# Prologue reordering over all five queues: inverse deviations of the last three batches moved from Pool to ScalarE and VectorE, statistics, tables, ReLU and x load rescheduled, extra TensorE fill matmuls

A Trainium2 kernel in raw Bass, reviewed for correctness before it was run.

## The reference

~~~python
import numpy as np
import jax
import jax.numpy as jnp
def _softmax(x, axis=-1):
    return jax.nn.softmax(x, axis=axis)
def _gelu(x):
    return jax.nn.gelu(x, approximate=True)
def _silu(x):
    return jax.nn.silu(x)
def _sigmoid(x):
    return jax.nn.sigmoid(x)
def _layernorm(x, axis=-1, eps=1e-05):
    m = jnp.mean(x, axis=axis, keepdims=True)
    v = jnp.var(x, axis=axis, keepdims=True)
    return (x - m) / jnp.sqrt(v + eps)
def _scatter_add(tgt, idx, src, axis=0):
    return tgt.at[idx].add(src)
def _segment_sum(src, seg, n):
    return jax.ops.segment_sum(src, seg, n)
kernel_name = 'mk_sandwich_d1_jaxref_r8_a56e11'
def setup_inputs(seed: int=0):
    np.random.seed(seed)
    _w = jnp.asarray
    def _L0_attn_setup():
        import jax, jax.numpy as jnp
        import numpy as np
        DIM = 128
        BATCH = 4
        SEQ = 512
        key = jax.random.key(seed)
        ks = jax.random.split(key, 5)
        s = 1.0 / np.sqrt(DIM)
        x = jax.random.normal(ks[0], (BATCH, SEQ, DIM), dtype=jnp.float32)
        W_in = jax.random.uniform(ks[1], (DIM, DIM), jnp.float32, -s, s)
        b_in = jax.random.uniform(ks[2], (DIM,), jnp.float32, -s, s)
        W_out = jax.random.uniform(ks[3], (DIM, DIM), jnp.float32, -s, s)
        b_out = jax.random.uniform(ks[4], (DIM,), jnp.float32, -s, s)
        decay = jnp.float32(0.25)
        mix = jnp.float32(0.5)
        return {'x': x, 'W_in': W_in, 'b_in': b_in, 'W_out': W_out, 'b_out': b_out, 'decay': decay, 'mix': mix}
    _L0_attn_in = _L0_attn_setup()
    def _L0_ffn_setup():
        import jax, jax.numpy as jnp
        import numpy as np
        E = 8
        TOPK = 2
        D = 128
        F = 512
        B, S = (2, 64)
        def _gmm(x, W, expert_onehot):
            return jnp.einsum('te,td,edf->tf', expert_onehot, x, W)
        key = jax.random.key(seed)
        k1, k2, k3, k4, k5 = jax.random.split(key, 5)
        scale_d = 1.0 / np.sqrt(D)
        scale_f = 1.0 / np.sqrt(F)
        return {'inputs': jax.random.normal(k1, (B, S, D), jnp.float32), 'gate_kernel': jax.random.normal(k2, (D, E), jnp.float32) * scale_d, 'w0': jax.random.normal(k3, (E, D, F), jnp.float32) * scale_d, 'w1': jax.random.normal(k4, (E, D, F), jnp.float32) * scale_d, 'wo': jax.random.normal(k5, (E, F, D), jnp.float32) * scale_f}
    _L0_ffn_in = _L0_ffn_setup()
    _d = {'L0_attn_x': _L0_attn_in['x'], 'L0_attn_W_in': _L0_attn_in['W_in'], 'L0_attn_b_in': _L0_attn_in['b_in'], 'L0_attn_W_out': _L0_attn_in['W_out'], 'L0_attn_b_out': _L0_attn_in['b_out'], 'L0_attn_decay': _L0_attn_in['decay'], 'L0_attn_mix': _L0_attn_in['mix'], 'L0_ffn_gate_kernel': _L0_ffn_in['gate_kernel'], 'L0_ffn_w0': _L0_ffn_in['w0'], 'L0_ffn_w1': _L0_ffn_in['w1'], 'L0_ffn_wo': _L0_ffn_in['wo']}
    _x0 = _d['L0_attn_x']
    _d['L0_attn_x'] = jax.random.normal(jax.random.fold_in(jax.random.key(seed), 1), (8, 512, 128), dtype=_x0.dtype)
    del _x0
    return _d
def reference(L0_attn_x, L0_attn_W_in, L0_attn_b_in, L0_attn_W_out, L0_attn_b_out, L0_attn_decay, L0_attn_mix, L0_ffn_gate_kernel, L0_ffn_w0, L0_ffn_w1, L0_ffn_wo):
    def _L0_attn_ref(x, W_in, b_in, W_out, b_out, decay, mix):
        import jax, jax.numpy as jnp
        import numpy as np
        DIM = 128
        BATCH = 4
        SEQ = 512
        shifted = jnp.pad(x, ((0, 0), (1, 0), (0, 0)))[:, :-1]
        inp = mix * x + (1.0 - mix) * shifted
        h = jax.nn.relu(jnp.einsum('bsd,ed->bse', inp, W_in) + b_in)
        def step(state, h_t):
            state = state * decay + h_t
            return (state, state)
        h_t_major = jnp.swapaxes(h, 0, 1)
        _, states = jax.lax.scan(step, jnp.zeros((x.shape[0], x.shape[2]), x.dtype), h_t_major)
        states = jnp.swapaxes(states, 0, 1)
        return jnp.einsum('bsd,ed->bse', states, W_out) + b_out
    def _L0_ffn_ref(inputs, gate_kernel, w0, w1, wo):
        import jax, jax.numpy as jnp
        import numpy as np
        E = 8
        TOPK = 2
        D = 128
        F = 512
        B, S = (2, 64)
        def _gmm(x, W, expert_onehot):
            return jnp.einsum('te,td,edf->tf', expert_onehot, x, W)
        dtype = inputs.dtype
        gate_logits = jnp.einsum('bsd,de->bse', inputs, gate_kernel)
        weights, selected_experts = jax.lax.top_k(gate_logits, TOPK)
        weights = jax.nn.softmax(weights.astype(jnp.float32), axis=-1).astype(dtype)
        inputs_2d = jnp.reshape(inputs, (-1, D))
        flat_sel = jnp.ravel(selected_experts)
        sort_idx = jnp.argsort(flat_sel)
        rep = jnp.repeat(inputs_2d, TOPK, axis=0)
        sorted_hidden = jnp.take(rep, sort_idx, axis=0)
        T = flat_sel.shape[0]
        group_sizes = jnp.zeros((E,), jnp.int32).at[flat_sel].add(1)
        expert_ids = jnp.repeat(jnp.arange(E), group_sizes, total_repeat_length=T)
        onehot = jax.nn.one_hot(expert_ids, E, dtype=dtype)
        layer_1 = _gmm(sorted_hidden, w0, onehot)
        layer_2 = _gmm(sorted_hidden, w1, onehot)
        intermediate = jax.nn.silu(layer_1) * layer_2
        layer_3 = _gmm(intermediate, wo, onehot)
        unsort = jnp.take(layer_3, jnp.argsort(sort_idx), axis=0)
        combined = unsort * jnp.ravel(weights)[:, None]
        out = jnp.sum(combined.reshape(-1, TOPK, D), axis=1)
        return out.reshape(inputs.shape).astype(dtype)
    x = L0_attn_x
    x = x + _layernorm(_L0_attn_ref(_layernorm(x, axis=-1), L0_attn_W_in, L0_attn_b_in, L0_attn_W_out, L0_attn_b_out, L0_attn_decay, L0_attn_mix), axis=-1)
    x = x + _layernorm(_L0_ffn_ref(_layernorm(x, axis=-1), L0_ffn_gate_kernel, L0_ffn_w0, L0_ffn_w1, L0_ffn_wo), axis=-1)
    return x
_drawn_inputs = setup_inputs
def setup_inputs(seed=0):
    import zlib
    import numpy as np
    out = dict(_drawn_inputs(seed))
    spreads = {}
    factors = {}
    for name, (base, spread) in spreads.items():
        noise = np.random.default_rng([zlib.crc32(name.encode()), seed]).standard_normal(out[name].shape)
        drawn = base * np.exp(spread * noise) if base else spread * noise
        out[name] = jnp.asarray(drawn.astype(out[name].dtype))
    for name, factor in factors.items():
        out[name] = (out[name] * factor).astype(out[name].dtype)
    return out
~~~

## The kernel before

This version passed the check below.

Parts that the change does not touch are left out, as marked.

~~~python
from contextlib import ExitStack
import concourse.bass as bass
from concourse import mybir
F32 = mybir.dt.float32
BF16 = mybir.dt.bfloat16
I32 = mybir.dt.int32
U32 = mybir.dt.uint32
ALU = mybir.AluOpType
ACT = mybir.ActivationFunctionType
AX = mybir.AxisListType
P = 128
B, S, D = 8, 512, 128
E, F, K = 8, 512, 2
T = B * S
G = S // P
FC = F // P
EPS = 1e-5
REGION = T + P
ROW = D + 3
TILES = T * K // P + E - 1
SPARE = TILES - T * K // P
NO_PAIR = 2 * K * T
WCOLS = E * F
W_CHUNKS = WCOLS // D
BIAS_ROWS = 96
STEP = 8
PHASES = B - 1
EARLY_GROUPS = 1
EARLY_TILES = STEP + 2 * EARLY_GROUPS - (E - 1)
FULL_TILES = STEP * (PHASES - 1)
LAST_TILES = TILES - FULL_TILES
FIRST_OLD_TILES = FULL_TILES + STEP
OLD_TILES = FULL_TILES + STEP + E - 1
CLASSES = 3
ROUNDS = range(PHASES - 1)
RING = 16
Y_SLOTS = 4
ROWS = 3
REST = 5
X_LOADS = 5
PAIRS = 4
ROOT2, ROOT3 = 3, 3
FIRST_IN_SLOTS = 3
TURNED_FROM = 4
SPARE_PHASE = 3
WIDE = D + E
Z_WIDE = E + D
X_ROW = D + E + D
RANK_AT, TOTAL_AT, EARLY_AT = G * E, 2 * G * E, 2 * G * E + E
GROUPS = ((0, 2), (2, 4), (4, 6), (6, 7), (7, 8))
SD_GROUPS = ((0, 2), (2, 4), (4, 6), (6, 7), (7, 8))
def sandwich_kernel(nc, x_in, x_turned_in, w_in_turned_in, b_in_in, w_out_in, b_out_in, decay_in, mix_in,
                    gate_in, w0_in, w1_in, wo_in, out):
    ctx = ExitStack()
    with ctx:
        def sb(name, shape, dt=F32):
            return ctx.enter_context(nc.sbuf_tensor("sb_" + name, shape, dt))
        def sem(name):
            return ctx.enter_context(nc.semaphore(name))
        def pair(name, shape, dt=F32):
            return [sb(f"{name}{n}", shape, dt) for n in range(2)]
        expert_rows = nc.dram_tensor("expert_rows", [E * REGION + SPARE * P, ROW], F32)
        pair_rows = nc.dram_tensor("pair_rows", [T * K, D], F32)
# ... lines 64 to 176 left out
        bank = [ctx.enter_context(nc.psum_tensor(f"bank{n}", [P, 512], F32)) for n in range(8)]
# ... lines 178 to 209 left out
        s_sent = [sem(f"rows_sent{n}") for n in range(ROWS)]
        rest = {n: sem("rest_" + n) for n in "stats mv sd rs mean".split()}
        s_early_sent = sem("early_rows_sent")
        s_spare, s_pads = sem("spare_rows"), sem("pads")
# ... lines 214 to 218 left out
        s_y_sent = [sem(f"y_sent{n}") for n in range(Y_SLOTS)]
        names_d = "out_end m stats mv sd rs nm normed normed_here normed_end out"
        d = {n: sem("d_" + n) for n in names_d.split()}
        s_pairs_in = [sem(f"pairs_in{n}") for n in range(len(GROUPS))]
# ... lines 223 to 229 left out
        EARLY_SENDS = 16 * K * EARLY_GROUPS
        def sent_by(b):
            return 16 * K * G * (b // ROWS + 1) - (EARLY_SENDS if b % ROWS == 1 else 0)
        def first_tile(p):
            return (0, EARLY_TILES)[p] if p < 2 else STEP * (p - 1)
        def tiles_of_phase(p):
            return range(first_tile(p), first_tile(p + 1) if p < PHASES else TILES)
# ... lines 237 to 250 left out
        def slots():
            for t in range(TILES + 5):
                yield t // STEP, t % STEP, t
        def is_tile(t):
            return 0 <= t < TILES
        def is_batch(b):
            return 0 <= b < B
        def batch_at(t, ahead):
            b, odd = divmod(t + ahead, STEP)
            return b + 1 if odd == 0 and FIRST_IN_SLOTS <= b + 1 < B else None
        block = ctx.enter_context(nc.Block())
        @block.sync
        def _(sp):
            tokens = x_in.rearrange("b (j p) d -> p (b j) d", p=P)
            def load_x(n, first, end):
                sp.dma_start(x[:, first * G:end * G, 0:D],
                             tokens[:, first * G:end * G]).then_inc(s_x[n], 16)
# ... lines 268 to 270 left out
                             ).then_inc(s_w_in[n], 16)
            def load_turned(n, first, end):
                sp.dma_start(x_turned[:, first * S:end * S],
                             x_turned_in[:, first * S:end * S]).then_inc(s_turned[n], 16)
            load_x(0, 0, 1)
            load_turned(0, 0, 1)
            sp.dma_start(gate_w[:, 0:E], gate_in).then_inc(s_gate_w, 16)
            load_x(1, 1, 2)
            load_turned(1, 1, 2)
            sp.wait_ge(s_gate_w, 16 * 2)
            load_x(2, 2, 3)
            load_turned(2, 2, 3)
            load_x(3, 3, 4)
            load_turned(3, 3, 4)
            load_turned(4, 4, B)
            load_w(0, w0_in)
            load_w(1, w1_in)
            load_x(4, 4, B)
            sp.dma_start(w_raw[:, 2 * WCOLS:].rearrange("p (e c n) -> p e c n", e=E, c=FC),
                         wo_in.rearrange("e (c p) n -> p e c n", p=P)).then_inc(s_w_in[2], 16)
            def first_row(t):
                return sp.value_load(tile_row_i[0:1, t:t + 1], min_val=0,
                                     max_val=E * REGION + (SPARE - 1) * P)
            def load_tile(t, first):
                sp.dma_start(taken_rows[:, t % RING, :],
                             expert_rows[bass.ds(first, P), :]).then_inc(s_rows_in[t % RING], 16)
            for p in range(PHASES + 1):
                if p == PHASES:
                    sp.wait_ge(a["count"], B)
                    for e in range(E):
                        first = sp.value_load(pad_start_i[0:1, e:e + 1], min_val=e * REGION,
                                              max_val=e * REGION + T)
                        sp.dma_start(expert_rows[bass.ds(first, P), :],
# ... lines 304 to 369 left out
        def _(pool):
# ... lines 371 to 376 left out
            pool.wait_ge(s_pool_step, 1)
            pool.affine_select(out=ident, in_=ident, compare_op=ALU.not_equal, fill=1.0,
                               base=0, pattern=[[-1, P]], channel_multiplier=1)
            pool.affine_select(out=wide[:, 0:D], in_=wide[:, 0:D], compare_op=ALU.not_equal,
                               fill=1.0 - 1.0 / D, base=0, pattern=[[-1, P]],
                               channel_multiplier=1)
            pool.affine_select(out=before_b[:], in_=before_b[:], compare_op=ALU.is_gt, fill=0.0,
                               base=0, pattern=[[1, P]], channel_multiplier=-1)
            pool.memset(pad_row[:, D:D + 1], float(NO_PAIR))
            pool.iota(expert_i[:], pattern=[[1, E]], base=0, channel_multiplier=0)
            pool.iota(token2_i[:].rearrange("p (b j) -> p b j", b=B),
                      pattern=[[K * S, B], [K, G]], base=0, channel_multiplier=K * G)
            pool.iota(tile_i[:], pattern=[[P, LAST_TILES]], base=0,
                      channel_multiplier=0).then_inc(s_pool_const, 1)
            def late_power(k, late, b, ready, variance, sd, rs):
                pool.wait_ge(*ready)
                pool.tensor_tensor(sd[:], variance, eps[:].broadcast_to([P, G]),
                                   ALU.add).then_inc(a[f"late{k}"], 1)
                pool.wait_ge(a[f"late{k}"], late + 1)
                pool.tensor_tensor(rs[:], sd[:], minus_half[:].broadcast_to([P, G]),
                                   ALU.pow).then_inc(a[f"late_rs{k}"], 1)
            def rest_power():
                pool.wait_ge(rest["mv"], 1)
                pool.tensor_tensor(rest_sd[:], rest_mv[:, :, 1],
                                   eps[:].broadcast_to([P, (B - REST) * G]),
                                   ALU.add).then_inc(rest["sd"], 1)
                pool.wait_ge(rest["sd"], 1)
                pool.tensor_tensor(rest_rs[:], rest_sd[:],
                                   minus_half[:].broadcast_to([P, (B - REST) * G]),
                                   ALU.pow).then_inc(rest["rs"], 1)
            def split_bias():
                pool.wait_ge(s_const, 1)
                pool.wait_ge(s_fold, 1)
                pool.tensor_copy(b_part[0][:], b_rows[:]).then_inc(s_split, 1)
                pool.wait_ge(s_split, 1)
                pool.tensor_tensor(b_rest[:], b_rows[:], b_part[0][:],
                                   ALU.subtract).then_inc(s_split, 1)
                pool.wait_ge(s_split, 2)
                pool.tensor_copy(b_part[1][:], b_rest[:]).then_inc(s_split, 1)
                pool.wait_ge(s_split, 3)
                pool.tensor_tensor(b_rest2[:], b_rest[:], b_part[1][:],
                                   ALU.subtract).then_inc(s_split, 1)
                pool.wait_ge(s_split, 4)
                pool.tensor_copy(b_part[2][:], b_rest2[:]).then_inc(s_split, 1)
                pool.wait_ge(s_split, 5)
# ... lines 422 to 463 left out
            def one_over_sd(g, first, end):
                pool.wait_ge(d["mv"], end)
                pool.tensor_tensor(
                    sd4[:, first * G:end * G], mv4[:, first * G:end * G, 1],
                    eps[:].broadcast_to([P, (end - first) * G]), ALU.add).then_inc(d["sd"], 1)
                pool.wait_ge(d["sd"], g + 1)
                pool.tensor_tensor(
                    rs4[:, first * G:end * G], sd4[:, first * G:end * G],
                    minus_half[:].broadcast_to([P, (end - first) * G]),
                    ALU.pow).then_inc(d["rs"], 1)
            split_bias()
            for b in (0, 1):
                for n in range(K * G):
                    send_row(b, n)
            for k, s, t in slots():
                a_slot(k, s, t)
                send_y(t - 4)
                if t == STEP:
                    rest_power()
                if t == FIRST_OLD_TILES + 9:
                    one_over_sd(0, *SD_GROUPS[0])
                elif t == FIRST_OLD_TILES + 11:
                    one_over_sd(1, *SD_GROUPS[1])
                elif t == FIRST_OLD_TILES + 13:
                    one_over_sd(2, *SD_GROUPS[2])
            one_over_sd(3, *SD_GROUPS[3])
        @block.scalar
        def _(act):
            act.dma_start(gate_w[:, E:], w_in_turned_in).then_inc(s_gate_w, 16)
            for to, of, s in ((mix, mix_in, s_mix), (decay, decay_in, s_small)):
                act.dma_start(to[:], of.rearrange("(o n) -> o n", o=1).broadcast_to(
                    [P, 1])).then_inc(s, 16)
            act.dma_start(b_col[:], b_out_in.rearrange("(p o) -> p o", o=1)).then_inc(s_small, 16)
            act.dma_start(w_out[:], w_out_in).then_inc(s_small, 16)
            act.dma_start(b_in[:], b_in_in.rearrange("(p o) -> p o", o=1)).then_inc(s_b_in, 16)
            act.wait_ge(s_const, 1)
            act.activation(unused[:], eps[:], ACT.Sqrt)
            def root1(b):
                act.wait_ge(a["mv1"], b + 1)
                act.activation(sd1[b][:], mv1[b][:, :, 1], ACT.Sqrt,
                               bias=eps[:]).then_inc(a["sd1"], 1)
            def folded_gates():
                act.wait_ge(s_gate_ps, 1)
                act.activation(wide[:, D:], p_gates, ACT.Copy).then_inc(s_gate_c, 1)
            def keep_z(b):
                act.wait_ge(a["z_ps"], 2 * b + 2)
                for h in range(2):
# ... lines 511 to 517 left out
                                          scale=D ** -0.5,
                                          accum_out=attn_square[b % 2][:, j:j + 1])
                last.then_inc(a["attn_square"], 1)
            def root2(b):
                act.wait_ge(a["attn_square"], b + 1)
                act.activation(sd2[b % 2][:], attn_square[b % 2][:], ACT.Sqrt,
                               bias=eps[:]).then_inc(a["sd2"], 1)
            def root3(b):
                act.wait_ge(a["mean_square"], b + 1)
                act.activation(sd3[b % 2][:], mean_square[b % 2][:], ACT.Sqrt,
                               bias=eps[:]).then_inc(a["sd3"], 1)
            def mean_of_x(b):
                act.wait_ge(a["mv1"], b + 1)
                act.activation(mean1[b][:], mv1[b][:, :, 0], ACT.Copy,
                               scale=-D ** -0.5).then_inc(a["mean1"], 1)
            def rest_means():
                act.wait_ge(rest["mv"], 1)
                act.activation(rest_mean[:], rest_mv[:, :, 0], ACT.Copy,
                               scale=-D ** -0.5).then_inc(rest["mean"], 1)
            def squares(b, first, end):
                if b < REST:
                    means, at = mean1[b], 0
                else:
                    means, at = rest_mean, (b - REST) * G
                if first == 0:
                    act.wait_ge(a["x1"], b + 1)
                    act.wait_ge(*((a["mean1"], b + 1) if b < REST else (rest["mean"], 1)))
                    wait(act, a["mean_square"], b)
                    wait(act, a["late_rs3"], b - ROOT3 - 1)
                for j in range(first, end):
                    last = act.activation(square[:, j, :], x_tile(b, j), ACT.Square, scale=D ** -0.5,
                                          bias=means[:, at + j:at + j + 1],
                                          accum_out=mean_square[b % 2][:, j:j + 1])
                if end == G:
                    last.then_inc(a["mean_square"], 1)
            def scale_z(b, first, end):
                if b < REST:
                    rs, at = rs1[b], 0
                else:
                    rs, at = rest_rs, (b - REST) * G
                if first == 0:
                    act.wait_ge(*((a["rs1"], b + 1) if b < REST else (rest["rs"], 1)))
                    act.wait_ge(a["z_kept"], b - 1)
                for j in range(first, end):
                    last = act.activation(z_tile(b, j), z_tile(b, j), ACT.Copy,
                                          scale=rs[:, at + j:at + j + 1])
                if end == G:
                    last.then_inc(a["z_scaled"], 1)
            def shift(b):
                act.wait_ge(s_const, 2)
                act.wait_ge(a["turned_ps"], b - TURNED_FROM + 1)
                act.activation(shifted[b % 2][:, 1:S], p_turned[:, 0:S - 1], ACT.Copy,
                               scale=one_minus_mix[:]).then_inc(a["shifted"], 1)
            def relu(b):
                if b == 0:
                    act.wait_ge(s_b_in, 16)
                if b < TURNED_FROM:
                    act.wait_ge(a["hidden_ps"], b + 1)
                else:
                    act.wait_ge(a["mixed"], b - TURNED_FROM + 1)
                act.activation(hidden[b % 2], p_mixed[:] if b < TURNED_FROM else mixed[b % 2],
                               ACT.Relu, bias=b_in[:]).then_inc(a["hidden"], 1)
            def normalise3(b, first, end):
                n, to = b % 2, row[b % ROWS]
                if first == 0:
# ... lines 583 to 588 left out
                for j in range(first, end):
                    act.activation(to[:, j, 0:D], x_tile(b, j), ACT.Identity,
                                   scale=rs3[n][:, j:j + 1],
                                   bias=nm3[n][:, j:j + 1]).then_inc(a["xn2"], 1)
            def a_slot(t, part):
                to_scale, to_shift, to_relu = (
# ... lines 595 to 597 left out
                if part == 0:
                    if to_shift[0] is not None:
                        shift(to_shift[0])
                    if to_relu[0] is not None and to_relu[0] > FIRST_IN_SLOTS:
                        relu(to_relu[0])
                    if norm3_next is not None:
                        normalise3(norm3_next, 1, 2)
                    if to_scale[1] is not None:
                        scale_z(to_scale[1], 1, 2)
                    if squares_next is not None:
                        squares(squares_next, 2, 3)
                elif part == 1:
                    if norm3_next is not None:
                        normalise3(norm3_next, 2, 3)
                    if to_scale[2] is not None:
                        scale_z(to_scale[2], 2, 3)
# ... lines 614 to 636 left out
            chunks = {}
            def chunk_of(t):
                if not is_tile(t):
                    return
# ... lines 641 to 645 left out
                chunks[t] = act.value_load(tile_chunk_i[0:1, t:t + 1], min_val=0,
                                           max_val=(E - 1) * FC)
            def fetch_w0(t):
                if not is_tile(t):
                    return
# ... lines 651 to 672 left out
            def normalise4(g, b, first, end):
                if first == 0:
                    act.wait_ge(d["nm"], g + 1)
                for n in range(b * G + first, b * G + end):
                    last = act.activation(sums(n), sums(n), ACT.Identity,
                                          scale=rs4[:, n:n + 1], bias=nm4[:, n:n + 1])
                if end == G:
                    last.then_inc(d["normed"], 1)
            def root_last():
                last = slice((B - 1) * G, B * G)
                act.wait_ge(d["mv"], B)
                act.activation(sd4[:, last], mv4[:, last, 1], ACT.Sqrt,
                               bias=eps[:]).then_inc(d["sd"], 1)
            def normalise_last():
                act.wait_ge(d["nm"], len(SD_GROUPS))
                for n in range((B - 1) * G, (B - 1) * G + G // 2):
                    last = act.activation(sums(n), sums(n), ACT.Identity,
                                          scale=rs4[:, n:n + 1], bias=nm4[:, n:n + 1])
                last.then_inc(d["normed_end"], 1)
            root1(0)
            folded_gates()
            relu(0)
            root1(1)
            squares2(0)
            root2(0)
            relu(1)
            root1(2)
            mean_of_x(0)
            squares(0, 0, G)
            root3(0)
            normalise3(0, 0, G)
            keep_z(2)
            mean_of_x(1)
            squares2(1)
            root2(1)
            keep_z(3)
            relu(2)
            root1(3)
            squares(1, 0, G)
            root3(1)
            normalise3(1, 0, G)
            keep_z(4)
            keep_z(5)
            mean_of_x(2)
            squares2(2)
            root2(2)
            keep_z(6)
            relu(3)
            squares(2, 0, G)
            root3(2)
            keep_z(7)
            root1(4)
            mean_of_x(3)
            mean_of_x(4)
            act.activation(unused[:], eps[:], ACT.Silu)
            chunk_of(0)
            fetch_w0(0)
            for k, s, t in slots():
                first_part(t)
                if t == 0:
                    normalise3(2, 0, G)
                if t == STEP + 1:
                    rest_means()
                take_y(t - 4)
                tanh_of_gaps(t)
                a_slot(t, 0)
                chunk_of(t + 1)
                gate_curve(t - 1)
                fetch_w0(t + 1)
                a_slot(t, 1)
                a_slot(t, 2)
                if t == FIRST_OLD_TILES + 11:
                    normalise4(0, 0, 0, 2)
                elif t == FIRST_OLD_TILES + 12:
                    normalise4(0, 0, 2, G)
                elif t == FIRST_OLD_TILES + 13:
# ... lines 749 to 753 left out
            normalise4(2, 4, 0, G)
            act.activation(unused[:], eps[:], ACT.Sqrt)
            root_last()
            normalise_last()
        @block.vector
        def _(dve):
            dve.memset(eps[:], EPS)
            dve.memset(minus_half[:], -0.5)
            for n in range(2):
                dve.memset(shifted[n][:, 0:1], 0.0)
# ... lines 764 to 795 left out
            def decays():
                dve.tensor_scalar(decay_row[:].rearrange("p (j n) -> p j n", j=G),
                                  ones_f[:, None, :].broadcast_to([P, G, P]), decay[:], None,
                                  ALU.mult)
            def mean_var(k, b, mv, of):
                wait_apart(dve, a[f"stats{k}"], b + 1 - (ROOT2 if k == 2 else 0))
                n = b % len(mv)
                for j in range(G):
                    last = dve.bn_aggr(mv[n][:, j, :], of[n][:, j, :])
                last.then_inc(a[f"mv{k}"], 1)
            def inverse(k, b, root_last, sd, rs):
                n = b % len(rs)
                if b < root_last:
                    dve.wait_ge(a[f"sd{k}"], b + 1)
                    dve.reciprocal(rs[n][:], sd[n][:]).then_inc(a[f"rs{k}"], 1)
                    dve.wait_ge(a[f"rs{k}"], b + 1)
                else:
                    dve.wait_ge(a[f"late_rs{k}"], b - root_last + 1)
# ... lines 814 to 818 left out
            def scale_half(b, h):
                rs = rs1[b][:, 2 * h:2 * h + 2, None].broadcast_to([P, 2, D])
                if b < 2:
                    dve.wait_ge(a["z_ps"], 2 * b + h + 1)
                    of = z_of_half(b, h)[:, :, E:]
                else:
                    dve.wait_ge(a["z_kept"], b - 1)
                    of = rows_of_half(b, h)[:, :, WIDE:]
                dve.tensor_tensor(rows_of_half(b, h)[:, :, WIDE:], of, rs,
                                  ALU.mult).then_inc(a["zs"], 1)
            def scale_z(b):
                inverse(1, b, REST, sd1, rs1)
                scale_half(b, 0)
                scale_half(b, 1)
            def keep_logits(b):
                for h in range(2):
                    last = dve.tensor_copy(rows_of_half(b, h)[:, :, D:WIDE],
                                           z_of_half(b, h)[:, :, 0:E])
                last.then_inc(a["logits"], 1)
            def rest_sums(first, end):
                if first == 0:
                    dve.wait_ge(s_x[X_LOADS - 1], 16)
                for n in range(first, end):
                    last = dve.bn_stats(rest_stats[:, n, :], x[:, REST * G + n, 0:D])
                if end == (B - REST) * G:
                    last.then_inc(rest["stats"], 1)
            def rest_mean_var():
                dve.wait_ge(rest["stats"], 1)
                for n in range((B - REST) * G):
                    last = dve.bn_aggr(rest_mv[:, n, :], rest_stats[:, n, :])
                last.then_inc(rest["mv"], 1)
            def mix_rows(b):
                dve.wait_ge(a["shifted"], b - TURNED_FROM + 1)
                dve.scalar_tensor_tensor(out=mixed[b % 2], in0=p_turned[:], scalar=mix[:],
                                         in1=shifted[b % 2], op0=ALU.mult,
                                         op1=ALU.add).then_inc(a["mixed"], 1)
            def scan(b):
                dve.wait_ge(a["hidden"], b + 1)
                dve.tensor_tensor_scan(states[b % 2], decay_row[:], hidden[b % 2], 0.0, ALU.mult,
                                       ALU.add).then_inc(a["states"], 1)
            def sums2(b):
                wait_apart(dve, a["attn_ps"], b + 1)
                for j in range(G):
                    last = dve.bn_stats(stats2[b % 2][:, j, :], p_attn(b, j)[:, 0:D])
                last.then_inc(a["stats2"], 1)
            def residual(b):
                inverse(2, b, ROOT2, sd2, rs2)
                wait_logits(dve, b)
                for j in range(G):
# ... lines 868 to 871 left out
            def offset3(b):
                inverse(3, b, ROOT3, sd3, rs3)
                if b < REST:
                    means = mv1[b][:, :, 0]
                else:
                    means = rest_mv[:, (b - REST) * G:(b - REST + 1) * G, 0]
                wait(dve, a["xn2"], G * (b - 1))
                dve.scalar_tensor_tensor(out=nm3[b % 2][:], in0=means, scalar=-1.0,
# ... lines 880 to 894 left out
            def choose(b):
                n = b % 2
                dve.wait_ge(a["choice"], b + 1)
                dve.tensor_tensor(
                    onehot[n][:].rearrange("p k j e -> p k j e"),
                    expert_i[:, None, None, :].broadcast_to([P, K, G, E]),
                    choice8[n][:, :, 0:K].rearrange("p j k -> p k j")[:, :, :, None].broadcast_to(
                        [P, K, G, E]), ALU.is_equal).then_inc(a["onehot"], 1)
                dve.tensor_tensor(gap[n][:], top8[n][:, :, 1], top8[n][:, :, 0],
# ... lines 904 to 922 left out
            def put(b):
                n = b % 2
                dve.wait_ge(a["rank_ps"], b + 1)
                dve.tensor_tensor(
                    place4[n][:].rearrange("p k j e -> p k (j e)"),
                    onehot[n][:].rearrange("p k j e -> p k (j e)"),
                    p_rank[:, None, :].broadcast_to([P, K, G * E]),
                    ALU.mult).then_inc(a["place4"], 1)
                if b == 1:
# ... lines 932 to 995 left out
            def rows_of_tiles(p):
                n, tiles = len(tiles_of_phase(p)), tiles_of_phase(p)
                dve.wait_ge(s_b, done["skipped"])
                dve.scalar_tensor_tensor(
                    out=tile_row_i[:, tiles.start:tiles.stop], in0=tile_f[:, 0:n],
                    scalar=used[:, 0:1], in1=skipped[:, 0:n], op0=ALU.add,
                    op1=ALU.add).then_inc(s_table, 1)
            def use_tiles(p):
                taken_now = float(len(tiles_of_phase(p)) * P)
                done["clipped"] = signal(dve.tensor_scalar(clipped[:], ends[:], taken_now,
# ... lines 1006 to 1189 left out
            chunks = {}
            def chunk_of(t):
                if not is_tile(t):
                    return
# ... lines 1194 to 1248 left out
            def aggregate(b):
                dve.wait_ge(d["stats"], b + 1)
                for n in range(b * G, (b + 1) * G):
                    last = dve.bn_aggr(mv4[:, n, :], stats4[:, n, :])
                last.then_inc(d["mv"], 1)
            def offset(g):
                first, end = SD_GROUPS[g]
                dve.wait_ge(d["rs"], g + 1)
                dve.scalar_tensor_tensor(out=nm4[:, first * G:end * G],
                                         in0=mv4[:, first * G:end * G, 0], scalar=-1.0,
# ... lines 1259 to 1266 left out
            def one_over_last():
                last = slice((B - 1) * G, B * G)
                dve.wait_ge(d["sd"], len(SD_GROUPS))
                dve.reciprocal(rs4[:, last], sd4[:, last]).then_inc(d["rs"], 1)
            def add(b):
                dve.tensor_tensor(x[:, b * G:(b + 1) * G, 0:D], x[:, b * G:(b + 1) * G, 0:D],
# ... lines 1273 to 1279 left out
            def add_last(j):
                return dve.tensor_tensor(
                    x[:, (B - 1) * G + j:(B - 1) * G + j + 2, 0:D],
                    x[:, (B - 1) * G + j:(B - 1) * G + j + 2, 0:D],
                    half_of_pairs(B - 1, 0)[:, j:j + 2], ALU.add)
            def table_start(p):
                full_tiles(p)
                expert_ends(p)
                experts_past(p)
            def table_end(p):
                experts_of_tiles(p)
                rows_skipped(p)
                rows_of_tiles(p)
            def start1(b):
                sums1(b)
                mean_var(1, b, mv1, stats1)
            def start2(b):
                sums2(b)
                mean_var(2, b, mv2, stats2)
            constants()
            start1(0)
            bands()
            scale_z(0)
            keep_logits(0)
            bias_columns()
            decays()
            start1(1)
            folded_weights()
            scan(0)
            scale_z(1)
            keep_logits(1)
            start1(2)
            residual(0)
            top(0)
            choice(0)
            choose(0)
            offset3(0)
            put(0)
            tags(0)
            scan(1)
            start1(3)
            scale_z(2)
            residual(1)
            top(1)
            choice(1)
            choose(1)
            offset3(1)
            put(1)
            tags(1)
            scan(2)
            scale_z(3)
            table_start(0)
            table_end(0)
            use_tiles(0)
            residual(2)
            top(2)
            choice(2)
            choose(2)
            offset3(2)
            put(2)
            tags(2)
            start1(4)
            inverse(1, 4, REST, sd1, rs1)
            chunk_of(0)
            fetch_w1(0)
            for k, s, t in slots():
                if t == 0:
                    table_start(1)
                elif t == 1:
                    table_end(1)
                elif t == 2:
                    use_tiles(1)
                    table_start(2)
                elif t == 3:
                    table_end(2)
                elif t == 4:
                    use_tiles(2)
                if k in ROUNDS:
                    table_slot(k + 2, s, 0)
                    a_slot(t, 0)
                chunk_of(t + 1)
                times_gate_curve(t - 1)
                fetch_w1(t + 1)
                pairs_of_tiles(t)
                if k in ROUNDS:
                    table_slot(k + 2, s, 1)
                    a_slot(t, 1)
                if t in (STEP - 3, STEP - 2, STEP - 1):
                    rest_sums((t - STEP + 3) * G, (t - STEP + 4) * G)
                elif t == STEP:
                    rest_mean_var()
                if t == FIRST_OLD_TILES + 6:
                    sum_pairs(0, 0)
                    stats_of(0)
                elif t == FIRST_OLD_TILES + 7:
                    aggregate(0)
                    sum_pairs(0, 1)
                    stats_of(1)
                elif t == FIRST_OLD_TILES + 8:
                    aggregate(1)
                    sum_pairs(1, 2)
                    stats_of(2)
                elif t == FIRST_OLD_TILES + 9:
                    aggregate(2)
                    sum_pairs(1, 3)
                    stats_of(3)
# ... lines 1386 to 1428 left out
        def _(pe):
# ... lines 1430 to 1434 left out
            def fold_weights():
# ... lines 1436 to 1438 left out
                pe.matmul(p_b_wide, b_cols[:], fold, start=True,
                          stop=True).then_inc(s_fold_ps, 1)
            def times_folded(b):
                if b == 0:
                    pe.wait_ge(s_gate_c, 1)
# ... lines 1444 to 1459 left out
            def mix_and_turn(b):
                if b == 0:
                    pe.wait_ge(s_band, 2)
                else:
                    pe.wait_ge(a["hidden"], b)
                pe.matmul(p_mixed[:], zero_b[:], ones_b[0:1, None, :].broadcast_to([1, G, P]),
                          start=True, stop=False)
# ... lines 1467 to 1503 left out
            def ranks(b):
# ... lines 1505 to 1518 left out
                for j in range(G - 1):
                    pe.matmul(p_rank[:, (j + 1) * E:G * E], ones_b[:],
                              taken[n][:, j:j + 1, :].broadcast_to([P, G - 1 - j, E]),
                              start=False, stop=False)
                pe.matmul(p_rank, ones_b[0:1, :],
                          region_b[0:1, None, :].broadcast_to([1, G, E]), start=False,
                          stop=False)
                pe.matmul(p_rank, ones_b[:],
                          taken[n][:, G:G + 1, :].broadcast_to([P, G, E]), start=False,
                          stop=True).then_inc(a["rank_ps"], 1)
            def a_slot(t, part):
# ... lines 1530 to 1548 left out
            chunks = {}
            def chunk_of(t):
                if is_tile(t):
                    for p in range(PHASES + 1):
# ... lines 1553 to 1566 left out
            def last_layer(t):
# ... lines 1568 to 1572 left out
                elif t == 1:
                    pe.wait_ge(a["hidden"], TURNED_FROM)
                pe.wait_ge(c["gated"], t + 1)
                wait(pe, c["y"], t - 1)
# ... lines 1577 to 1581 left out
                last.then_inc(c["y_ps"], 1)
            def fill(bank, n):
                for _ in range(n):
                    pe.matmul(bank[:], ones_b[:], ones_b[:, None, :].broadcast_to([P, FC, P]),
                              start=True, stop=True)
            fill(bank[4], 9)
            pe.wait_ge(s_pool_const, 1)
            fold_gates()
            fill(bank[4], 1)
            times_folded(0)
            mix_and_turn(0)
            fold_weights()
            times_folded(1)
            times_w_out(0)
            mix_and_turn(1)
            times_folded(2)
            ranks(0)
            times_w_out(1)
            times_folded(3)
            mix_and_turn(2)
            times_folded(4)
            ranks(1)
            times_folded(5)
            times_w_out(2)
            times_folded(6)
            mix_and_turn(3)
            times_folded(7)
            ranks(2)
            pe.wait_ge(a["z_kept"], B - 2)
            fill(p_l1, 10)
            for k, s, t in slots():
                if is_tile(t - 1):
                    pe.wait_ge(c["xeT"], t)
                turn_tile(t)
                if t == 0:
                    fill(p_l1, 2)
                two_layers(t - 1)
                a_slot(t, 0)
                chunk_of(t)
                last_layer(t - 2)
                a_slot(t, 1)
_INS = ["L0_attn_x", "x_turned", "w_in_turned", "L0_attn_b_in", "L0_attn_W_out", "L0_attn_b_out",
        "L0_attn_decay", "L0_attn_mix", "L0_ffn_gate_kernel", "L0_ffn_w0", "L0_ffn_w1",
        "L0_ffn_wo"]
def kernel(**inputs):
# ... lines 1627 to 1635 left out
    for name in _INS:
        array = np.ascontiguousarray(laid[name]).reshape(np.shape(laid[name]) or (1,))
        arrays["in_" + name] = array
        args.append(nc.dram_tensor("in_" + name, array.shape, _mybir.dt.from_np(array.dtype),
                                   kind="ExternalInput").ap())
    out = nc.dram_tensor("out_dram", (B, S, D), F32, kind="ExternalOutput").ap()
# ... lines 1642 to 1645 left out
~~~

## The change

The change shortens the stretch before the tile loop and takes work out of its first slots. The statistics of batches 5 to 7 are now made in the prologue: VectorE runs `rest_sums` and `rest_mean_var`, ScalarE takes the root while the Sqrt table is still active, and VectorE takes the reciprocal in place of Pool's `pow`. `load_x(4, 4, B)` is issued ahead of the weights so that these statistics have their data, and `start1(1)`, `start1(4)`, `relu(3)` and table phase 1 move to where their engines have time. Extra `fill` matmuls keep TensorE busy while it would otherwise wait.

~~~diff
--- before.py
+++ after.py
@@ -282,11 +282,11 @@
             load_turned(2, 2, 3)
             load_x(3, 3, 4)
             load_turned(3, 3, 4)
             load_turned(4, 4, B)
+            load_x(4, 4, B)
             load_w(0, w0_in)
             load_w(1, w1_in)
-            load_x(4, 4, B)
             sp.dma_start(w_raw[:, 2 * WCOLS:].rearrange("p (e c n) -> p e c n", e=E, c=FC),
                          wo_in.rearrange("e (c p) n -> p e c n", p=P)).then_inc(s_w_in[2], 16)
             def first_row(t):
                 return sp.value_load(tile_row_i[0:1, t:t + 1], min_val=0,
@@ -394,17 +394,8 @@
                                    ALU.add).then_inc(a[f"late{k}"], 1)
                 pool.wait_ge(a[f"late{k}"], late + 1)
                 pool.tensor_tensor(rs[:], sd[:], minus_half[:].broadcast_to([P, G]),
                                    ALU.pow).then_inc(a[f"late_rs{k}"], 1)
-            def rest_power():
-                pool.wait_ge(rest["mv"], 1)
-                pool.tensor_tensor(rest_sd[:], rest_mv[:, :, 1],
-                                   eps[:].broadcast_to([P, (B - REST) * G]),
-                                   ALU.add).then_inc(rest["sd"], 1)
-                pool.wait_ge(rest["sd"], 1)
-                pool.tensor_tensor(rest_rs[:], rest_sd[:],
-                                   minus_half[:].broadcast_to([P, (B - REST) * G]),
-                                   ALU.pow).then_inc(rest["rs"], 1)
             def split_bias():
                 pool.wait_ge(s_const, 1)
                 pool.wait_ge(s_fold, 1)
                 pool.tensor_copy(b_part[0][:], b_rows[:]).then_inc(s_split, 1)
@@ -477,10 +468,8 @@
                     send_row(b, n)
             for k, s, t in slots():
                 a_slot(k, s, t)
                 send_y(t - 4)
-                if t == STEP:
-                    rest_power()
                 if t == FIRST_OLD_TILES + 9:
                     one_over_sd(0, *SD_GROUPS[0])
                 elif t == FIRST_OLD_TILES + 11:
                     one_over_sd(1, *SD_GROUPS[1])
@@ -529,8 +518,12 @@
             def mean_of_x(b):
                 act.wait_ge(a["mv1"], b + 1)
                 act.activation(mean1[b][:], mv1[b][:, :, 0], ACT.Copy,
                                scale=-D ** -0.5).then_inc(a["mean1"], 1)
+            def rest_root():
+                act.wait_ge(rest["mv"], 1)
+                act.activation(rest_sd[:], rest_mv[:, :, 1], ACT.Sqrt,
+                               bias=eps[:]).then_inc(rest["sd"], 1)
             def rest_means():
                 act.wait_ge(rest["mv"], 1)
                 act.activation(rest_mean[:], rest_mv[:, :, 0], ACT.Copy,
                                scale=-D ** -0.5).then_inc(rest["mean"], 1)
@@ -705,33 +698,35 @@
             mean_of_x(1)
             squares2(1)
             root2(1)
             keep_z(3)
+            mean_of_x(2)
+            mean_of_x(3)
             relu(2)
             root1(3)
             squares(1, 0, G)
             root3(1)
             normalise3(1, 0, G)
             keep_z(4)
             keep_z(5)
-            mean_of_x(2)
+            root1(4)
+            mean_of_x(4)
             squares2(2)
             root2(2)
             keep_z(6)
-            relu(3)
+            keep_z(7)
+            chunk_of(0)
+            fetch_w0(0)
+            rest_root()
             squares(2, 0, G)
             root3(2)
-            keep_z(7)
-            root1(4)
-            mean_of_x(3)
-            mean_of_x(4)
             act.activation(unused[:], eps[:], ACT.Silu)
-            chunk_of(0)
-            fetch_w0(0)
+            relu(3)
+            normalise3(2, 0, G // 2)
             for k, s, t in slots():
                 first_part(t)
                 if t == 0:
-                    normalise3(2, 0, G)
+                    normalise3(2, G // 2, G)
                 if t == STEP + 1:
                     rest_means()
                 take_y(t - 4)
                 tanh_of_gaps(t)
@@ -846,8 +841,11 @@
                 dve.wait_ge(rest["stats"], 1)
                 for n in range((B - REST) * G):
                     last = dve.bn_aggr(rest_mv[:, n, :], rest_stats[:, n, :])
                 last.then_inc(rest["mv"], 1)
+            def rest_inverse():
+                dve.wait_ge(rest["sd"], 1)
+                dve.reciprocal(rest_rs[:], rest_sd[:]).then_inc(rest["rs"], 1)
             def mix_rows(b):
                 dve.wait_ge(a["shifted"], b - TURNED_FROM + 1)
                 dve.scalar_tensor_tensor(out=mixed[b % 2], in0=p_turned[:], scalar=mix[:],
                                          in1=shifted[b % 2], op0=ALU.mult,
@@ -1302,11 +1300,11 @@
             scale_z(0)
             keep_logits(0)
             bias_columns()
             decays()
-            start1(1)
             folded_weights()
             scan(0)
+            start1(1)
             scale_z(1)
             keep_logits(1)
             start1(2)
             residual(0)
@@ -1322,34 +1320,35 @@
             residual(1)
             top(1)
             choice(1)
             choose(1)
+            start1(4)
             offset3(1)
             put(1)
             tags(1)
             scan(2)
             scale_z(3)
             table_start(0)
             table_end(0)
             use_tiles(0)
+            rest_sums(0, (B - REST) * G)
+            rest_mean_var()
+            inverse(1, 4, REST, sd1, rs1)
             residual(2)
             top(2)
             choice(2)
             choose(2)
+            rest_inverse()
             offset3(2)
             put(2)
             tags(2)
-            start1(4)
-            inverse(1, 4, REST, sd1, rs1)
             chunk_of(0)
             fetch_w1(0)
+            table_start(1)
+            table_end(1)
+            use_tiles(1)
             for k, s, t in slots():
-                if t == 0:
-                    table_start(1)
-                elif t == 1:
-                    table_end(1)
-                elif t == 2:
-                    use_tiles(1)
+                if t == 1:
                     table_start(2)
                 elif t == 3:
                     table_end(2)
                 elif t == 4:
@@ -1363,12 +1362,8 @@
                 pairs_of_tiles(t)
                 if k in ROUNDS:
                     table_slot(k + 2, s, 1)
                     a_slot(t, 1)
-                if t in (STEP - 3, STEP - 2, STEP - 1):
-                    rest_sums((t - STEP + 3) * G, (t - STEP + 4) * G)
-                elif t == STEP:
-                    rest_mean_var()
                 if t == FIRST_OLD_TILES + 6:
                     sum_pairs(0, 0)
                     stats_of(0)
                 elif t == FIRST_OLD_TILES + 7:
@@ -1594,19 +1589,24 @@
             times_folded(1)
             times_w_out(0)
             mix_and_turn(1)
             times_folded(2)
+            fill(bank[4], 6)
             ranks(0)
+            pe.wait_ge(a["hidden"], 2)
+            fill(bank[5], 5)
             times_w_out(1)
             times_folded(3)
             mix_and_turn(2)
             times_folded(4)
             ranks(1)
             times_folded(5)
+            pe.wait_ge(a["hidden"], 3)
+            fill(bank[5], 4)
             times_w_out(2)
             times_folded(6)
+            times_folded(7)
             mix_and_turn(3)
-            times_folded(7)
             ranks(2)
             pe.wait_ge(a["z_kept"], B - 2)
             fill(p_l1, 10)
             for k, s, t in slots():
~~~

## The check

The check is the build for the chip, then a run in the instruction-level simulator with its race detector on. The run must end, and the outputs must be finite and agree with the reference within bounds. The ways it can end:

A. it passes
B. a data race: two accesses to the same memory (SBUF, PSUM or DRAM) that nothing orders, a PSUM bank conflict among them
C. a semaphore race: a wait that different increments can meet, or an increment or clear that is not ordered with a wait and can change what the wait sees
D. deadlock or hang: instructions wait on each other for ever, whether the build finds the cycle, the simulator stops, or the run times out
E. NaN or inf turns up in an output or on the way
F. wrong values: finite, but they differ from the reference by more than the check allows
G. a read of memory that was never written or still holds another tile's data, or an access out of bounds
H. the build refuses the kernel: no space, an operand or instruction that the hardware rules do not allow, or a check of the builder such as low-precision accumulation
I. the chip stops the program with an error

## The review, before the run

The kernel synchronises by hand. Even dependent instructions on one engine are ordered by that engine's own semaphore: `inverse` waits on `rs{k}`, `rest_mean_var` on `rest["stats"]`, ScalarE's `root2` on `attn_square`. A moved call can therefore remove an ordering that other code used.

**VectorE, `decays` to `scan(0)` (least trusted).** `decays()` writes `decay_row` and has no `then_inc`. `scan(b)` reads `decay_row` and waits only for `a["hidden"]`.
- Before, `start1(1)` stood between them. Its `mean_var` waits for `a["stats1"]` to reach 2, and that increment comes from `bn_stats` instructions issued after `decays`. The wait therefore also proved `decay_row` written.
- Now the order is `decays()`, `folded_weights()`, `scan(0)`.
- `hidden >= 1` comes from `relu(0)`, which needs `mix_and_turn(0)`, which needs `s_band >= 2`. Those increments come from work issued before `decays`.
- `s_fold_ps` comes from a matmul over `b_cols`, which `bias_columns` appears to fill before `decays`.
- Only a wait that leads back to VectorE's own later work, directly or through another engine, or an explicit drain, inside `folded_weights` would close the gap. Its body is not shown. Its visible role, moving folded PSUM results into `b_rows` and the folded weights and raising `s_fold` for Pool, needs neither.
- The Trainium skill's VectorE page says the pipeline drain does not make a same-engine read after write safe.

**Rest chain.** `rest["mv"]` is raised once by `rest_mean_var`. `rest_root` waits 1 and raises `rest["sd"]`, `rest_inverse` waits 1 and raises `rest["rs"]`, and ScalarE's `scale_z(b >= 5)` waits 1. Pool's old increments are gone, so no count doubles. Sqrt with `bias=eps[:]` followed by `reciprocal` is the form batches 0 to 4 already use. Safe.

**Counts.** `root1` runs 0, 1, 2, 3, 4, `mean_of_x` runs 0 to 4, `start1` runs 0 to 4 and `relu` runs 0 to 3. Each threshold keeps its meaning. `mean1`, `mv1` and `sd1` are indexed by batch.

**Deadlock.**
- `mean_of_x(3)` waits `mv1 >= 4`. `start1(3)` follows `scan(1)`, which needs `relu(1)`, and that is earlier on ScalarE.
- `root1(4)` waits `mv1 >= 5`. `start1(4)` follows `choose(1)`, which needs `root2(1)`, also earlier.
- `rest_root` needs `use_tiles(0)` passed on VectorE, which needs `relu(2)`, `root1(3)` and `keep_z(3)`, all earlier.
- TensorE's wait for `hidden >= 3` follows `mix_and_turn(2)`, and `relu(2)` does not need any later TensorE work.
- `keep_z(7)` now precedes `relu(3)`, matched by `times_folded(7)` before `mix_and_turn(3)`. No cycle found.

**Reuse of `hidden`.** `relu(3)` rewrites the buffer read by `scan(1)`. `mix_and_turn(3)` still follows `times_w_out(2)`, which consumes the output of `scan(2)`, so `scan(1)` has finished.

**Fills.** The `hidden >= 2` and `hidden >= 3` waits before `fill(bank[5], ...)` fit bank 5 being `p_mixed`: the last `relu` has read it, and the next `mix_and_turn` restarts it with `start=True`. `fill(bank[4], 6)` has no wait. It is sound if no other engine's earlier access to that bank is left unordered and no live data stands in it, but the bank map is not shown. This is the second suspicion.

**Tables.** Phase 1 runs back to back as phase 0 already does. Phase order and `s_table` order are unchanged, and `table_start(2)` still follows `use_tiles(1)` and `put(2)`.

**`normalise3(2)`.** It is split 0 to 2 and 2 to 4. The waits sit in the `first == 0` half, and `xn2` still receives four increments.

**x load.** It has its own semaphore `s_x[4]`, so issue order is free. Shapes and dtypes do not change.

Chances: A 0.36, B 0.51, C 0.02, D 0.04, E 0.01, F 0.03, G 0.01, H 0.015, I 0.005.

Forecast: B

## The result

The version failed with a data race.

~~~text
RaceCondition: Single-core race (core 0)
READ(sb_decay_row) without proper synchronization with prior op WRITE(sb_decay_row) which is DVE instruction #33, but this READ is only synchronized with DVE instructions through #32.
Prior Instruction I-4005 : DVE TensorScalarPtr out=[dt.float32@sb_decay_row_set:[[512, 128], [1, 512]]] in=[dt.float32@sb_ones_f_set:[[128, 128], [0, 4], [1, 128]], dt.float32@sb_decay_set:[[1, 128], [1, 1]]] op0=AluOpType.mult reverse0=False op1=AluOpType.bypass reverse1=False apply_transpose=False is_tensor_scalar_addr=False is_scalar_tensor_tensor=False is_tensor_tensor_scan=False negate_second_output=False 
Current Instruction I-4010 : DVE TensorScalarPtr wait:S[a_hidden]>=1 out=[dt.float32@sb_early_set+3072:[[4096, 128], [1, 512]]] in=[dt.float32@sb_decay_row_set:[[512, 128], [1, 512]], 0, dt.float32@sb_early_set+1024:[[4096, 128], [1, 512]]] op0=AluOpType.mult reverse0=False op1=AluOpType.add reverse1=False apply_transpose=False is_tensor_scalar_addr=False is_scalar_tensor_tensor=True is_tensor_tensor_scan=True negate_second_output=False  update:S[a_states]++1
~~~

## The repair

A later version passed the same check. Against the failing version:

~~~diff
--- before.py
+++ after.py
@@ -785,19 +785,19 @@
                 dve.tensor_scalar(b_cols[:], ones_f[:, 0:BIAS_ROWS], b_col[:], None,
                                   ALU.mult).then_inc(s_b_cols, 1)
             def folded_weights():
                 dve.wait_ge(s_fold_ps, 1)
                 dve.tensor_copy(w_out_wide[:], p_w_wide)
                 dve.tensor_copy(b_rows[:], p_b_wide).then_inc(s_fold, 1)
             def decays():
                 dve.tensor_scalar(decay_row[:].rearrange("p (j n) -> p j n", j=G),
                                   ones_f[:, None, :].broadcast_to([P, G, P]), decay[:], None,
-                                  ALU.mult)
+                                  ALU.mult).then_inc(s_band, 1)
             def mean_var(k, b, mv, of):
                 wait_apart(dve, a[f"stats{k}"], b + 1 - (ROOT2 if k == 2 else 0))
                 n = b % len(mv)
                 for j in range(G):
                     last = dve.bn_aggr(mv[n][:, j, :], of[n][:, j, :])
                 last.then_inc(a[f"mv{k}"], 1)
             def inverse(k, b, root_last, sd, rs):
                 n = b % len(rs)
                 if b < root_last:
@@ -845,18 +845,20 @@
             def rest_inverse():
                 dve.wait_ge(rest["sd"], 1)
                 dve.reciprocal(rest_rs[:], rest_sd[:]).then_inc(rest["rs"], 1)
             def mix_rows(b):
                 dve.wait_ge(a["shifted"], b - TURNED_FROM + 1)
                 dve.scalar_tensor_tensor(out=mixed[b % 2], in0=p_turned[:], scalar=mix[:],
                                          in1=shifted[b % 2], op0=ALU.mult,
                                          op1=ALU.add).then_inc(a["mixed"], 1)
             def scan(b):
+                if b == 0:
+                    dve.wait_ge(s_band, 3)
                 dve.wait_ge(a["hidden"], b + 1)
                 dve.tensor_tensor_scan(states[b % 2], decay_row[:], hidden[b % 2], 0.0, ALU.mult,
                                        ALU.add).then_inc(a["states"], 1)
             def sums2(b):
                 wait_apart(dve, a["attn_ps"], b + 1)
                 for j in range(G):
                     last = dve.bn_stats(stats2[b % 2][:, j, :], p_attn(b, j)[:, 0:D])
                 last.then_inc(a["stats2"], 1)
             def residual(b):
~~~

## Which parts matter

Each of these was run through the same check:

- only the part of the repair at lines 794 to 794 (from `ALU.mult)`) of the failing version: failed with a data race, as before
- only the part of the repair at lines 854 to 854 (from `dve.wait_ge(a["hidden"], b + 1)`) of the failing version: deadlocked ("DeadlockException: Deadlock detected! / simulate(): machine quiescent with 51 timeline(s) still parked — deadlock: /   core 0 I-1392: parked on SemWait { wait: SyncWait { sync_type: semaphore, id: 165, ant_name: Some("a_place"), wait_mode: sem_ge_imm, wait_value: Some(1), wait_reg: None }, receive_overhead_ns: 8 }")

## Why

**The fault.** `decays()` writes `decay_row` with one `dve.tensor_scalar(...)` that ends in `ALU.mult)` and raises no semaphore. `scan(b)` reads `decay_row` and waits only on `dve.wait_ge(a["hidden"], b + 1)`. No semaphore of its own ties the read to the write.

**Why it passed before.** The old VectorE order was `decays()`, `start1(1)`, `folded_weights()`, `scan(0)`. Inside `start1(1)`, `mean_var` calls `wait_apart(dve, a["stats1"], 2)`. The statistics that raise that count are issued by `sums1(1)`, after `decays` on the same queue, so a wait met by them also covered the earlier write. The bodies of `sums1` and `wait_apart` are not printed. However, `start1(1)` is the only call the change took from between the two, and `folded_weights()` is still there.

**What happens now.** `start1(1)` runs after `scan(0)`. Only two waits remain between the write and the read:
- `folded_weights` waits for `s_fold_ps`. That is raised by a TensorE matmul over `b_cols`, which VectorE fills before `decays`.
- `scan(0)` waits for `a["hidden"]`. That leads back through `relu(0)` and `mix_and_turn(0)` to `pe.wait_ge(s_band, 2)`, again raised by work ahead of `decays`.

Neither chain passes through the write. The message says so by number: the write is DVE instruction #33, and the read is synchronised only "through #32", the instruction just before. That #32 is the `b_cols` write fits the call order `bias_columns()`, `decays()`, but the numbering is not printed. The reading instruction carries `wait:S[a_hidden]>=1` and updates `a_states`, so it is `scan(0)`.

**The repair.** `decays` now ends in `.then_inc(s_band, 1)`, and `scan(0)` first does `dve.wait_ge(s_band, 3)`. The full repair passes and the wait alone deadlocks, so `s_band` otherwise stops at 2 and its third count is the `decay_row` write. TensorE's wait for 2 still concerns the earlier increments. The wait stands only under `b == 0`, which is enough: later scans follow it on the same VectorE queue. This is a real order between write and read, so it cures the fault and does not merely silence the check.

**Parts.** Both parts are needed.
- The increment alone left the same kind of failure, a data race, because nothing waited for the new count.
- The wait alone deadlocked. VectorE would stop at `scan(0)` waiting for a count of 3 that nobody raises. In VectorE's code `scan(0)` stands before `put(0)` and `tags(0)`. The printed waiter wants `a_place` to reach 1. By its name that count comes from those later placement steps, so the waiter is downstream of the stopped VectorE. The printed text names neither `s_band` nor the waiter's engine, and the line that raises `a_place` is not printed, so this placing is an inference.

The repair touches nothing else in the change. The moved Sqrt and reciprocal, the earlier x load, the table order and the extra fills all remain in the version that passed.

Moving `start1(1)` back ahead of `scan(0)` should also restore the order, but it would bring back the accidental dependence (not run).

## On a chip

The code leaves the read unordered on a chip too, and the Trainium skill's VectorE page measured stale same-engine reads after a write with no semaphore. The same page found that one intervening VectorE operation removed them, and here the two copies in `folded_weights` and their wait stand between, so stale decay values look unlikely but are not excluded. The chip was not run.

## The review in hindsight

The review was right and named the exact pair. The deciding step was to ask what the moved call had been proving: "`decays()` writes `decay_row` and has no `then_inc`", and then that the `stats1` wait in `start1(1)` "therefore also proved `decay_row` written". It traced both remaining waits back to work ahead of `decays`, which is what "through #32" states. The open point, a possible wait inside `folded_weights`, was marked as unseen; the body shown with the repair has only the `s_fold_ps` wait.

One thing was left out. The drain statement is correct, but it was taken from the VectorE page without that page's finding that one intervening operation removed the stale read, so it does not show that a chip would read stale values here. The second suspicion, `fill(bank[4], 6)`, proved harmless to the check: the repaired version keeps it and passes.

## What to carry to other kernels

When a call is moved in a hand-synchronised kernel, list every earlier write on that engine that raises no semaphore, and ask whether a wait inside the moved call was what ordered it. Position on the same queue did not satisfy the race detector here. Give the write its own increment and each engine that reads it a matching wait before that engine's first read, and add them together: here the increment alone still raced and the wait alone deadlocked.
